# A change to a kernel

A Trainium2 kernel in raw Bass. Each change is traced through the code before it is run; then its result is given, and at the end why.

## The inputs

From the reference program:

~~~python
kernel_name = 'mk_adaln_d1_jaxref_r8_78a280'
~~~

The reference program's inputs, by name, type and shape:

~~~text
L0_attn_x: float32 [16, 256, 128]
L0_attn_time_decay: float32 [1, 1, 128]
L0_attn_time_first: float32 [1, 1, 128]
L0_attn_time_mix_k: float32 [1, 1, 128]
L0_attn_time_mix_v: float32 [1, 1, 128]
L0_attn_time_mix_r: float32 [1, 1, 128]
L0_attn_Wk: float32 [128, 128]
L0_attn_Wv: float32 [128, 128]
L0_attn_Wr: float32 [128, 128]
L0_attn_Wo: float32 [128, 128]
L0_ffn_gate_w: float32 [8, 128]
L0_ffn_w1: float32 [8, 512, 128]
L0_ffn_w2: float32 [8, 128, 512]
L0_ffn_w3: float32 [8, 512, 128]
L0_c: float32 [16, 128]
L0_wmod: float32 [128, 768]
~~~

## The kernel

This version passes the check below. Parts that the changes do not touch are left out, as marked.

~~~python
from contextlib import ExitStack
import concourse.bass as bass
from concourse import mybir
F32 = mybir.dt.float32
BF16 = mybir.dt.bfloat16
I32 = mybir.dt.int32
U32 = mybir.dt.uint32
ALU = mybir.AluOpType
ACT = mybir.ActivationFunctionType
AX_X = mybir.AxisListType.X
P = 128
B, T, C = 16, 256, 128
TOKENS = B * T
E, F = 8, 512
FB = F // P
CHUNK = 512
SEQS = CHUNK // T
TILES = CHUNK // P
NCH = TOKENS // CHUNK
PAIRT = 2 * TILES
REGION = TOKENS + P
DUMMY = E * REGION
# ... lines 23 to 29 stand in the diff
EPS = 1e-5
JITTER2 = 0.02
assert (2 * TOKENS + E * (P - 1)) // P <= NT and NT % RING == 0
def bc(ap, axis, n):
    u = ap.unsqueeze(axis)
    shape = list(u.shape)
    shape[axis] = n
    return u.to_broadcast(shape)
def block_program(nc, x_d, par_d, wproj_d, gatew_d, w1_d, w3_d, w2_d, cT_d, wmod_d, out_d):
    with ExitStack() as ctx:
        def sb(name, shape, dt=F32):
            return ctx.enter_context(nc.sbuf_tensor(name, shape, dt))
        sems = {}
        def S(name):
            if name not in sems:
                sems[name] = ctx.enter_context(nc.semaphore(name))
            return sems[name]
        rows_d = nc.dram_tensor("expert_rows", [DUMMY + P, ROW], F32, kind="Internal").ap()
        y_d = nc.dram_tensor("choice_rows", [2 * TOKENS, C], F32, kind="Internal").ap()
        gates_d = nc.dram_tensor("gate_scratch", [B, 2 * C], F32, kind="Internal").ap()
        bank = [ctx.enter_context(nc.psum_tensor(f"bank{i}", [P, 512], F32)) for i in range(8)]
        pK, pV, pR, pXn, pXn2, pBack, pAttn, pSmall = bank
        pGate, pUp, pHt, pXt, pY = bank[0:2], bank[2:4], bank[4:6], bank[6], bank[7]
        pLogit = pSmall[:, 0:TILES * E]
        pRank = pSmall[:, 64:64 + PAIRT * E]
        pCount = pSmall[:, 192:192 + E]
        ident = sb("ident", [P, P])
        before = sb("before", [P, P], BF16)
        ones = sb("ones", [P, P], BF16)
        ones8 = sb("ones8", [P, E])
        eps = sb("eps", [P, 1])
        par = sb("par", [P, 5])
        wproj = sb("wproj", [P, 4, C])
        wnow = sb("wnow", [P, 3, C])
        wprev = sb("wprev", [P, 3, C])
# ... lines 65 to 72 left out
        wmod = sb("wmod", [P, 6 * C])
        mods = sb("mods", [P, 4, B])
        gsign = sb("gsign", [B, 2 * C])
        gabs = sb("gabs", [B, 2 * C])
        graw = sb("graw", [B, 2 * C])
        gone = sb("gone", [B, 2 * C])
        gfix = sb("gfix", [B, 2 * C])
        gates = sb("gates", [P, B, 2, C])
# ... lines 81 to 86 stand in the diff
        thr = sb("thr", [P, TOKENS // P])
        pcol = sb("pcol", [P, 2])
        ids = sb("ids", [P, 2, TOKENS // P], I32)
        padrow = sb("padrow", [P, ROW])
        xs = sb("xs", [P, TOKENS // P, C])
        bn1 = sb("bn1", [P, TILES, 6])
# ... lines 93 to 109 stand in the diff
        sa_ = sb("state_a", [P, CHUNK + 1])
        sb_ = sb("state_b", [P, CHUNK + 1])
        num0 = sb("num0", [P, CHUNK])
        num = sb("num", [P, CHUNK])
        den0 = sb("den0", [P, CHUNK])
        den1 = sb("den1", [P, CHUNK])
        den = sb("den", [P, CHUNK])
        rabs = sb("rabs", [P, CHUNK])
        rexp = sb("rexp", [P, CHUNK])
        lden = sb("lden", [P, CHUNK])
# ... lines 120 to 126 stand in the diff
        pick = sb("pick", [P, 2, PAIRT, E])
        pbest = sb("pbest", [P, 2, PAIRT])
        hot = sb("hot", [P, 2, PAIRT, E])
        hots = sb("hots", [P, PAIRT, E], BF16)
        dif = sb("dif", [P, 2, PAIRT, E])
        mag = sb("mag", [P, 2, PAIRT, E])
        lim = sb("lim", [P, 2, PAIRT, E])
        keep = sb("keep", [P, 2, PAIRT, E])
        dexp = sb("dexp", [P, 2, PAIRT, E])
        kexp = sb("kexp", [P, 2, PAIRT, E])
        ksum = sb("ksum", [P, 2, PAIRT])
        base = sb("base", [P, E])
        pos = sb("pos", [P, PAIRT, E])
        hpos = sb("hpos", [P, 2, PAIRT, E])
        slot = sb("slot", [P, 2, PAIRT], I32)
# ... lines 142 to 146 left out
        padidx = sb("padidx", [P, E], I32)
# ... lines 148 to 155 left out
        table = sb("table", [1, 2, NT], I32)
        X = [sb(f"X{i}", [P, ROW]) for i in range(RING)]
        xT = [sb(f"xT{i}", [P, P]) for i in range(2)]
        sg = [sb(f"sg{i}", [P, F]) for i in range(2)]
        hh = [sb(f"hh{i}", [P, F]) for i in range(2)]
# ... lines 161 to 181 stand in the diff
            cut = 2 * TILES
            sp.dma_start(xs[:, 0:cut, :], xv[:, 0:cut, :]).then_inc(S("x_head"), 16)
            sp.dma_start(cT[:], cT_d).then_inc(S("cond_loaded"), 16)
            sp.dma_start(wmod[:], wmod_d).then_inc(S("cond_loaded"), 16)
            sp.dma_start(par[:], par_d).then_inc(S("par_loaded"), 16)
            sp.dma_start(wproj[:], wproj_d).then_inc(S("par_loaded"), 16)
            sp.dma_start(xs[:, cut:, :], xv[:, cut:, :]).then_inc(S("x_rest"), 16)
            sp.dma_start(gatew[:], gatew_d).then_inc(S("gatew_loaded"), 16)
            sp.wait_ge(S("gfix_ready"), 1)
            sp.dma_start(gates_d, gfix[:]).then_inc(S("gates_stored"), 16)
            sp.wait_ge(S("gates_stored"), 16)
            sp.dma_start(gates[:].rearrange("p b g c -> p (b g c)"),
                         gates_d.rearrange("b g -> (b g)").partition_broadcast(P)).then_inc(S("gates_loaded"), 16)
            sp.wait_ge(S("padrow_ready"), 2)
            sp.dma_start(rows_d[DUMMY:DUMMY + P, :], padrow[:]).then_inc(S("dummy_stored"), 16)
            sp.dma_start(w1[:], w1_d).then_inc(S("experts_loaded"), 16)
            sp.dma_start(w3[:], w3_d).then_inc(S("experts_loaded"), 16)
# ... lines 199 to 206 stand in the diff
                sp.dma_start(X[b][:], rows_d[bass.ds(row, P), :]).then_inc(S(f"tile_loaded{b}"), 16)
            for b in range(RING):
                load_tile(b, b)
            with sp.Fori(1, NT // RING, 1) as i:
                for b in range(RING):
                    sp.wait_ge(S(f"y_landed{b}"), i * 16)
                    load_tile(i * RING + b, b)
            for b in range(RING):
                sp.wait_ge(S(f"y_landed{b}"), 16 * NT // RING)
            yv = y_d.rearrange("(g k p) c -> p g k c", g=2, p=P)
            for c in range(NCH):
                for g in range(2):
                    sp.dma_start(ych[g][:, c * TILES:(c + 1) * TILES, :],
                                 yv[:, g, c * TILES:(c + 1) * TILES, :]).then_inc(S(f"y_loaded{c}"), 16)
            ov = out_d.rearrange("b (h p) c -> p (b h) c", p=P)
            for c in range(NCH):
                sp.wait_ge(S("out_ready"), c + 1)
                sp.dma_start(ov[:, c * TILES:(c + 1) * TILES, :],
                             xs[:, c * TILES:(c + 1) * TILES, :]).then_inc(S("out_stored"), 16)
            sp.wait_ge(S("out_stored"), 16 * NCH)
        @block.gpsimd
        def _(pool):
            pool.memset(ident[:], 0.0).then_inc(S("blank"), 1)
            pool.memset(before[:], 1.0).then_inc(S("blank"), 1)
            pool.memset(ones[:], 1.0).then_inc(S("ones_ready"), 1)
# ... lines 232 to 234 left out
            pool.affine_select(out=before[:], in_=before[:], compare_op=ALU.is_gt, fill=0.0, base=0,
                               pattern=[[1, P]], channel_multiplier=-1).then_inc(S("before_ready"), 1)
            fl = dict(allow_small_or_imprecise_dtypes=True)
            pool.iota(prio[:], [[-1, E]], base=E, channel_multiplier=0, **fl).then_inc(S("tables"), 1)
# ... lines 239 to 244 left out
            pool.iota(ids[:], [[TOKENS, 2], [P, TOKENS // P]], base=0, channel_multiplier=1).then_inc(S("ids_ready"), 1)
            pool.memset(padrow[:], 0.0).then_inc(S("padrow_ready"), 1)
            pool.wait_ge(S("padrow_ready"), 1)
            pool.iota(padrow[:, C:C + 1].bitcast(I32), [[0, 1]], base=NOWHERE, channel_multiplier=0)\
# ... lines 249 to 251 left out
            pool.tensor_tensor(wog[:], bc(wproj[:, 3, :], 1, B), gates[:, :, 0, :], ALU.mult)\
                .then_inc(S("wog_ready"), 1)
# ... lines 254 to 282 stand in the diff
                    rows_d, bass.IndirectOffsetOnAxis(ap=padidx[:, e:e + 1].bitcast(U32), axis=0),
                    padrow[:], None).then_inc(S("pads_landed"), 16)
            with pool.Fori(0, NT // RING, 1) as i:
                for b in range(RING):
                    pool.wait_ge(S("y_ready"), i * RING + (b + 1))
                    settle(pool)
                    pool.indirect_dma_start(
                        y_d, bass.IndirectOffsetOnAxis(ap=X[b][:, C:C + 1].bitcast(U32), axis=0), yy[b][:], None,
                        bounds_check=2 * TOKENS - 1, oob_is_err=False).then_inc(S(f"y_landed{b}"), 16)
        @block.tensor
        def _(pe):
            pe.wait_ge(S("cond_loaded"), 32)
            pe.wait_ge(S("csilu_ready"), 1)
            for n, j in enumerate((0, 1, 3, 4)):
                pe.matmul(pAttn[:, n * B:(n + 1) * B], wmod[:, j * C:(j + 1) * C], csilu[:], start=True, stop=True)
            for n, j in enumerate((2, 5)):
                m = pe.matmul(pBack[0:B, n * C:(n + 1) * C], csilu[:], wmod[:, j * C:(j + 1) * C],
# ... lines 300 to 302 left out
            def turn1(c, first=False):
                pe.wait_ge(S("xn_ready"), c + 1)
                if not first:
                    pe.wait_ge(S("hT_ready"), c)
                for k in range(TILES):
                    m = pe.transpose(pXn[:, k * P:(k + 1) * P], xn[:, k, :], ident[:])
                m.then_inc(S("xnT_ready"), 1)
            def project(c, n, dst, done):
                pe.matmul(seq2(dst[:]), wnow[:, n, :], hT[:, :, 1:], start=True, stop=False)
                pe.matmul(seq2(dst[:]), wprev[:, n, :], hT[:, :, 0:T], start=False, stop=True).then_inc(S(done), 1)
            def proj_k(c, first=False):
                pe.wait_ge(S("hT_ready"), c + 1)
                if not first:
                    pe.wait_ge(S("z_ready"), c)
                project(c, 0, pK, "k_ready")
            def proj_v(c, first=False):
                if not first:
                    pe.wait_ge(S("vprods_ready"), c)
                project(c, 1, pV, "v_ready")
            def proj_r(c, first=False):
# ... lines 323 to 371 stand in the diff
            proj_v(0, first=True)
            proj_r(0, first=True)
            pe.wait_ge(S("gatew_loaded"), 16)
# ... lines 375 to 387 stand in the diff
            m.then_inc(S("planT_ready"), 1)
            pe.wait_ge(S("table_ready"), 1)
            pe.wait_ge(S("experts_loaded"), 48)
            def turn_x(j, b, u, first=False):
# ... lines 392 to 394 left out
                pe.transpose(pXt[:, 0:P], X[b][:, 0:C], ident[:]).then_inc(S("tile_turned"), 1)
            def gate_up(j, b, first=False):
                off = pe.value_load(table[0:1, 1, bass.ds(j, 1)], min_val=0, max_val=(E - 1) * F)
# ... lines 398 to 400 left out
                pe.matmul(pGate[b % 2][:], xT[b % 2][:], w1[:, bass.ds(off, F)], start=True, stop=True)\
                    .then_inc(S("gate_ready"), 1)
                pe.matmul(pUp[b % 2][:], xT[b % 2][:], w3[:, bass.ds(off, F)], start=True, stop=True)\
# ... lines 404 to 422 left out
            def tile_step(s, b):
                flat = isinstance(s, int)
# ... lines 425 to 441 left out
        def _(act):
            act.preload_act_table_set("natural_log_exp_and_others")
            act.wait_ge(S("cond_loaded"), 32)
            act.activation(cexp[:], cT[:], ACT.Exp, scale=-1.0).then_inc(S("cexp_ready"), 1)
            act.wait_ge(S("par_loaded"), 32)
            act.activation(edecay[:], par[:, 0:1], ACT.Exp).then_inc(S("edecay_ready"), 1)
            act.wait_ge(S("eps_ready"), 1)
            def inv_std(c, mv, lnv, rstd, moments, logged, ready):
                act.wait_ge(S(moments), c + 1)
                act.activation(lnv[:], mv[:, :, 1], ACT.Ln, bias=eps[:, 0:1]).then_inc(S(logged), 1)
                act.wait_ge(S(logged), c + 1)
                act.activation(rstd[:], lnv[:], ACT.Exp, scale=-0.5).then_inc(S(ready), 1)
            def std1(c):
# ... lines 455 to 460 stand in the diff
                    act.wait_ge(S("r_ready"), c)
                for s in range(SEQS):
                    m = act.activation(hT[:, s, 1:], pXn[:, s * T:(s + 1) * T], ACT.Identity,
                                       scale=mods[:, 1, bass.ds(c * SEQS + s, 1)],
                                       bias=mods[:, 0, bass.ds(c * SEQS + s, 1)])
                m.then_inc(S("hT_ready"), 1)
            def modulate2(c):
                act.wait_ge(S("xn2T_ready"), c + 1)
                for s in range(SEQS):
                    m = act.activation(h2T[:, s * T:(s + 1) * T], pXn2[:, s * T:(s + 1) * T], ACT.Identity,
# ... lines 471 to 525 stand in the diff
                if not first:
                    act.wait_ge(S("up_ready"), j - 1)
                act.activation(xT[b % 2][:], pXt[:, 0:P], ACT.Copy).then_inc(S("xT_ready"), 1)
# ... lines 529 to 533 left out
            def weigh(j, b):
                act.wait_ge(S("down_ready"), j + 1)
                act.activation(yy[b][:], pY[:, 0:C], ACT.Copy, scale=X[b][:, C + 1:C + 2]).then_inc(S("y_ready"), 1)
            def tile_step(s, b):
                flat = isinstance(s, int)
                if not flat or s < NT:
                    silu(s, b, first=flat and s < 2)
                if not flat or s + 1 < NT:
                    take_x(s + 1, (b + 1) % RING, first=flat and s < 1)
                if not flat or s >= 2:
# ... lines 544 to 553 left out
        def _(dve):
# ... lines 555 to 559 left out
            dve.memset(ones8[:], 1.0).then_inc(S("edges_ready"), 1)
# ... lines 561 to 563 left out
            dve.reciprocal(cinv[:], cinv[:]).then_inc(S("cond"), 1)
            dve.wait_ge(S("cond"), 2)
            dve.tensor_tensor(csilu[:], cT[:], cinv[:], ALU.mult).then_inc(S("csilu_ready"), 1)
            def stats(c, bn, mv, told, ready):
                for k in range(TILES):
                    m = dve.bn_stats(bn[:, k, :], xs[:, bass.ds(c * TILES + k, 1), :])
                m.then_inc(S(told), 1)
                dve.wait_ge(S(told), c + 1)
                settle(dve)
                for k in range(TILES):
                    m = dve.bn_aggr(mv[:, k, :], bn[:, k, :])
                m.then_inc(S(ready), 1)
            def stats1(c):
# ... lines 577 to 598 stand in the diff
                m = dve.tensor_scalar_add(mods[:, m_, :], mp[:, m_, :], one)
            m.then_inc(S("mods_fixed"), 1)
            gp = pBack[0:B, 0:2 * C]
            dve.tensor_scalar(gsign[:], gp, 0.0, 2.0, ALU.is_ge, ALU.mult).then_inc(S("gate_parts"), 1)
            dve.tensor_copy(graw[:], gp).then_inc(S("gate_parts"), 1)
            dve.wait_ge(S("gate_parts"), 2)
            dve.scalar_tensor_tensor(gabs[:], graw[:], -1.0, graw[:], ALU.mult, ALU.max).then_inc(S("gate_parts"), 1)
            dve.tensor_scalar_add(gone[:], gsign[:], -1.0).then_inc(S("gate_parts"), 1)
            dve.wait_ge(S("gate_parts"), 4)
            dve.scalar_tensor_tensor(gfix[:], gabs[:], 0.25, gone[:], ALU.max, ALU.mult).then_inc(S("gfix_ready"), 1)
            dve.wait_ge(S("par_loaded"), 32)
            for n in range(3):
# ... lines 611 to 621 stand in the diff
                for s in range(SEQS):
                    m = dve.tensor_tensor_scan(pmax[:, s, 1:], wdecay[:, 0:1].to_broadcast([P, T]),
                                               pK[:, s * T:(s + 1) * T], NEG, ALU.add, ALU.max)
# ... lines 625 to 642 stand in the diff
                dve.wait_ge(S("a_ready"), c + 1)
                dve.tensor_tensor(num0[:], e1, sa_[:, 0:CHUNK], ALU.mult).then_inc(S("num0_ready"), 1)
                dve.wait_ge(S("den0_ready"), c + 1)
                dve.tensor_tensor(den1[:], den0[:], e2, ALU.add).then_inc(S("den1_ready"), 1)
                dve.wait_ge(S("num0_ready"), c + 1)
                dve.wait_ge(S("vprods_ready"), c + 1)
                dve.tensor_tensor(num[:], num0[:], ev[:], ALU.add).then_inc(S("num_ready"), 1)
                dve.wait_ge(S("den1_ready"), c + 1)
# ... lines 651 to 702 stand in the diff
                    dve.tensor_tensor(xc, xc, til(pAttn[:]), ALU.add).then_inc(S("x1_ready"), 1)
# ... lines 704 to 741 stand in the diff
                m.then_inc(S("plan_step"), 1)
                dve.wait_ge(S("plan_step"), made[0])
            dve.tensor_scalar(padidx[:], base[:], pcol[:, 0:1], None, ALU.add).then_inc(S("pads_ready"), 1)
            link(dve.tensor_tensor(cnt[:], base[:], ereg[:], ALU.subtract))
            link(dve.tensor_tensor(more[:], bc(cnt[:], 2, TOKENS // P), bc(thr[:], 1, E), ALU.is_gt))
            link(dve.tensor_reduce(ntile[:], more[:], AX_X, ALU.add))
            link(dve.tensor_tensor_scan(tend[:], ones8[:], ntile[:], 0.0, ALU.mult, ALU.add))
            link(dve.tensor_tensor(tstart[:], tend[:], ntile[:], ALU.subtract))
            link(dve.tensor_scalar(started[:], tstart[:], pcol[:, 0:1], None, ALU.is_le))
            link(dve.tensor_scalar(ended[:], tend[:], pcol[:, 0:1], None, ALU.is_le))
            link(dve.tensor_tensor(inside[:], started[:], ended[:], ALU.subtract))
            link(dve.scalar_tensor_tensor(rbase[:], tstart[:], -float(P), ereg[:], ALU.mult, ALU.add))
            link(dve.tensor_scalar(rowv[:], rbase[:], pcol[:, 1:2], None, ALU.add))
            link(dve.tensor_tensor(prod[:, 0, :], inside[:], rowv[:], ALU.mult))
            link(dve.tensor_tensor(prod[:, 1, :], inside[:], eoff[:], ALU.mult))
            link(dve.tensor_reduce(sums[:], prod[:], AX_X, ALU.add))
            dve.tensor_copy(plan[:, 1:2], sums[:, 1:2])
            dve.scalar_tensor_tensor(plan[:, 0:1], ended[:, E - 1:E], float(DUMMY), sums[:, 0:1],
                                     ALU.mult, ALU.add).then_inc(S("plan_ready"), 1)
# ... lines 761 to 763 left out
            def hidden(j, b, first=False):
# ... lines 765 to 768 left out
                dve.tensor_tensor(hh[b % 2][:], sg[b % 2][:], pUp[b % 2][:], ALU.mult).then_inc(S("h_ready"), 1)
# ... lines 770 to 778 left out
            with dve.Fori(0, NT // RING - 1, 1) as i:
                for u in range(RING):
                    hidden(i * RING + (RING + u), u)
                    take_h(i * RING + (RING + u - 1), (u + RING - 1) % RING)
# ... lines 783 to 798 stand in the diff
    import numpy as np
    import concourse.bacc as bacc
    from concourse.bass_utils import run_bass_kernel_spmd
    a = np.asarray
    arrays = {
        "x": a(L0_attn_x),
        "par": np.stack([a(v).reshape(-1) for v in (L0_attn_time_decay, L0_attn_time_first, L0_attn_time_mix_k,
# ... lines 806 to 810 left out
        "w2": a(L0_ffn_w2).reshape(E, C, FB, P).transpose(3, 0, 2, 1).reshape(P, E * F),
# ... lines 812 to 822 left out
~~~

## The check

Each version is built for the chip and then run in the instruction-level simulator with its race detector on. The run must end, and the outputs must be finite and agree with the reference within bounds. A version can fail by a data race, a semaphore race, a deadlock, NaN or inf, wrong values, a read of memory that it has not written, or a refusal by the build. The simulator fills memory that was never written with NaN and refuses most reads of bytes that still belong to an earlier tile.

## Change 1, to the kernel above

~~~diff
--- before.py
+++ after.py
@@ -23,7 +23,7 @@
 ROW = C + 2
 NT = 72
 RING = 8
-PAIR_DMAS = 16 * 2 * TILES
+PAIR_DMAS = 16 * 2 * PAIRT
 NEG = -1e38
 DROP = -3e38
 NOWHERE = 1 << 20
@@ -81,6 +81,7 @@
         wog = sb("wog", [P, B, C])
         edecay = sb("edecay", [P, 1])
         wdecay = sb("wdecay", [P, 1])
+        first_neg = sb("first_neg", [P, 1])
         prio = sb("prio", [P, E])
         ereg = sb("ereg", [P, E])
         eoff = sb("eoff", [P, E])
@@ -93,17 +94,18 @@
         mv1 = sb("mv1", [P, TILES, 2])
         lnv1 = sb("lnv1", [P, TILES])
         rstd1 = sb("rstd1", [P, TILES])
+        shift1 = sb("shift1", [P, TILES])
         bn2 = sb("bn2", [P, TILES, 6])
         mv2 = sb("mv2", [P, TILES, 2])
         lnv2 = sb("lnv2", [P, TILES])
         rstd2 = sb("rstd2", [P, TILES])
+        shift2 = sb("shift2", [P, TILES])
         xn = sb("xn", [P, TILES, C])
         xn2 = sb("xn2", [P, TILES, C])
         hT = sb("hT", [P, SEQS, T + 1])
         h2T = sb("h2T", [P, CHUNK])
         pmax = sb("pmax", [P, SEQS, T + 1])
         z = sb("z", [P, CHUNK])
-        arg = sb("arg", [P, 4, CHUNK])
         fac = sb("fac", [P, 4, CHUNK])
         fv = sb("fv", [P, CHUNK])
         ev = sb("ev", [P, CHUNK])
@@ -120,7 +122,7 @@
         garg = sb("garg", [P, CHUNK])
         gfac = sb("gfac", [P, CHUNK])
         yT = sb("yT", [P, CHUNK])
-        hrow = sb("hrow", [P, 2, 2, TILES, ROW])
+        hrow = sb("hrow", [P, 2, 2, 2, TILES, ROW])
         LL = sb("LL", [P, 2, PAIRT, E])
         top = sb("top", [P, 2, PAIRT])
         eq = sb("eq", [P, 2, PAIRT, E])
@@ -161,21 +163,27 @@
         hhT = [sb(f"hhT{i}", [P, F]) for i in range(2)]
         yy = [sb(f"yy{i}", [P, C]) for i in range(RING)]
         ych = [w[:].rearrange("p (k c) -> p k c", c=C) for w in (w1, w3)]
-        fsum = sb("fsum", [P, 2, TILES, C])
-        fgat = sb("fgat", [P, 2, TILES, C])
-        f1, e1, f2, e2 = (fac[:, i, :] for i in range(4))
+        f1, f2, e1, e2 = (fac[:, i, :] for i in range(4))
         seq2 = lambda ap: ap.rearrange("p (s t) -> p s t", s=SEQS)
         til = lambda ap: ap.rearrange("p (k c) -> p k c", k=TILES)
         def settle(eng):
             eng.sem_inc(S(f"settled_{eng.engine.name}"), 1)
         block = ctx.enter_context(nc.Block())
-        def front(eng, step):
-            step(0, 0)
-            with eng.Fori(0, (NCH - 2) // 2, 1) as i:
-                step(i * 2 + 1, 1)
-                step(i * 2 + 2, 0)
-            step(NCH - 1, 1)
-            step(NCH, 0)
+        def front(step):
+            step.loop = 0
+            for c in range(2):
+                step(c)
+            with step.engine.Fori(0, (NCH - 4) // 2, 1) as i:
+                step.loop = i
+                step(i * 2 + 2)
+                step(i * 2 + 3, odd=True)
+            for c in range(NCH - 2, NCH + 1):
+                step(c, odd=c == NCH - 1)
+        def step_kind(c):
+            flat = isinstance(c, int)
+            return flat and c == 0, not flat or c < NCH - 1, not flat or c < NCH - 2, not flat or c < NCH
+        def pair_of(c, loop, odd):
+            return (c - 3) // 2 if isinstance(c, int) else loop
         @block.sync
         def _(sp):
             xv = x_d.rearrange("b (h p) c -> p (b h) c", p=P)
@@ -199,8 +207,7 @@
             sp.dma_start(w2[:], w2_d).then_inc(S("experts_loaded"), 16)
             sp.wait_ge(S("dummy_stored"), 16)
             sp.wait_ge(S("pads_landed"), 16 * E)
-            sp.wait_ge(S("rows_landed0"), PAIR_DMAS * NCH // 2)
-            sp.wait_ge(S("rows_landed1"), PAIR_DMAS * NCH // 2)
+            sp.wait_ge(S("rows_landed"), PAIR_DMAS * NCH // 2)
             sp.wait_ge(S("table_ready"), 1)
             def load_tile(j, b):
                 row = sp.value_load(table[0:1, 0, bass.ds(j, 1)], min_val=0, max_val=DUMMY)
@@ -254,29 +261,26 @@
             pool.wait_ge(S("ids_ready"), 1)
             def address(q):
                 for h in range(2):
-                    pool.tensor_copy(hrow[:, h, :, :, C].bitcast(I32),
-                                     ids[:, :, bass.ds(q * PAIRT + h * TILES, TILES)]).then_inc(S(f"dest_ready{h}"), 1)
-            def scatter(q):
-                for h in range(2):
-                    pool.wait_ge(S(f"dest_ready{h}"), q + 1)
+                    m = pool.tensor_copy(hrow[:, q % 2, h, :, :, C].bitcast(I32),
+                                         ids[:, :, q * PAIRT + h * TILES:q * PAIRT + (h + 1) * TILES])
+                m.then_inc(S("dest_ready"), 1)
+            address(0)
+            address(1)
+            for q in range(NCH // 2):
                 pool.wait_ge(S("slots_ready"), q + 1)
                 pool.wait_ge(S("rows_ready"), q * 2 + 2)
-                settle(pool)
+                if q == 0:
+                    pool.wait_ge(S("dest_ready"), 2)
                 for h in range(2):
                     for k in range(TILES):
                         for g in range(2):
                             t = h * TILES + k
                             pool.indirect_dma_start(
                                 rows_d, bass.IndirectOffsetOnAxis(ap=slot[:, g, t:t + 1].bitcast(U32), axis=0),
-                                hrow[:, h, g, k, :], None).then_inc(S(f"rows_landed{h}"), 16)
-            address(0)
-            with pool.Fori(0, NCH // 2 - 1, 1) as q:
-                scatter(q)
-                for h in range(2):
-                    pool.wait_ge(S(f"rows_landed{h}"), q * PAIR_DMAS + PAIR_DMAS)
-                settle(pool)
-                address(q + 1)
-            scatter(NCH // 2 - 1)
+                                hrow[:, q % 2, h, g, k, :], None).then_inc(S("rows_landed"), 16)
+                if q + 2 < NCH // 2:
+                    pool.wait_ge(S("rows_landed"), PAIR_DMAS * (q + 1))
+                    address(q + 2)
             pool.wait_ge(S("pads_ready"), 1)
             for e in range(E):
                 pool.indirect_dma_start(
@@ -323,49 +327,51 @@
                 if not first:
                     pe.wait_ge(S("garg_ready"), c)
                 project(c, 2, pR, "r_ready")
-            def step(c, parity):
-                is0 = isinstance(c, int) and c == 0
-                last = isinstance(c, int) and c >= NCH - 1
-                ends = isinstance(c, int) and c == NCH
-                if not last:
+            def ranks(q):
+                pe.wait_ge(S("hots_ready"), q + 1)
+                hv = hots[:].rearrange("p t e -> p (t e)")
+                pe.matmul(pRank, before[:], hv, start=True, stop=False)
+                for d in range(1, PAIRT):
+                    m = pe.matmul(pRank[:, d * E:], ones[:], hv[:, 0:(PAIRT - d) * E],
+                                  start=False, stop=d == PAIRT - 1)
+                for t in range(PAIRT):
+                    m = pe.matmul(pCount, ones[:], hots[:, t, :], start=t == 0, stop=t == PAIRT - 1)
+                m.then_inc(S("ranks_ready"), 1)
+            def step(c, odd=False):
+                is0, has1, has2, has = step_kind(c)
+                if has1:
                     turn1(c + 1)
+                    proj_k(c + 1)
                 if not is0:
                     pe.wait_ge(S("xn2_ready"), c)
                     for k in range(TILES):
                         m = pe.transpose(pXn2[:, k * P:(k + 1) * P], xn2[:, k, :], ident[:])
                     m.then_inc(S("xn2T_ready"), 1)
-                if not last:
-                    proj_k(c + 1)
+                if odd:
+                    ranks(pair_of(c, step.loop, odd))
+                if has1:
+                    proj_v(c + 1)
                 if not is0:
                     pe.wait_ge(S("h2T_ready"), c)
                     for k in range(TILES):
                         m = pe.matmul(pLogit[:, k * E:(k + 1) * E], h2T[:, k * P:(k + 1) * P], gatew[:],
                                       start=True, stop=True)
                     m.then_inc(S("logits_ready"), 1)
+                    if not (isinstance(c, int) and c == 1):
+                        pe.wait_ge(S("rows_ready"), c - 1)
                     for k in range(TILES):
                         m = pe.transpose(pBack[:, k * P:(k + 1) * P], h2T[:, k * P:(k + 1) * P], ident[:])
                     m.then_inc(S("back_ready"), 1)
-                if not last:
-                    proj_v(c + 1)
+                if has1:
                     proj_r(c + 1)
-                if not ends:
+                if has:
                     pe.wait_ge(S("yT_ready"), c + 1)
                     for k in range(TILES):
                         m = pe.matmul(pAttn[:, k * P:(k + 1) * P], yT[:, k * P:(k + 1) * P],
                                       wog[:, bass.ds(c * SEQS + k // (TILES // SEQS), 1), :],
                                       start=True, stop=True)
                     m.then_inc(S("attn_ready"), 1)
-                if parity == 0 and not is0:
-                    q1 = c // 2 if isinstance(c, int) else step.pairs + 1
-                    pe.wait_ge(S("hots_ready"), q1)
-                    hv = hots[:].rearrange("p t e -> p (t e)")
-                    pe.matmul(pRank, before[:], hv, start=True, stop=False)
-                    for d in range(1, PAIRT):
-                        m = pe.matmul(pRank[:, d * E:], ones[:], hv[:, 0:(PAIRT - d) * E],
-                                      start=False, stop=d == PAIRT - 1)
-                    for t in range(PAIRT):
-                        m = pe.matmul(pCount, ones[:], hots[:, t, :], start=t == 0, stop=t == PAIRT - 1)
-                    m.then_inc(S("ranks_ready"), 1)
+            step.engine = pe
             pe.wait_ge(S("proj_ready"), 1)
             turn1(0, first=True)
             proj_k(0, first=True)
@@ -375,13 +381,8 @@
             pe.wait_ge(S("wog_ready"), 1)
             pe.wait_ge(S("before_ready"), 1)
             pe.wait_ge(S("ones_ready"), 1)
-            step(0, 0)
-            with pe.Fori(0, (NCH - 2) // 2, 1) as i:
-                step.pairs = i
-                step(i * 2 + 1, 1)
-                step(i * 2 + 2, 0)
-            step(NCH - 1, 1)
-            step(NCH, 0)
+            front(step)
+            ranks(NCH // 2 - 1)
             pe.wait_ge(S("plan_ready"), 1)
             for n in range(2):
                 m = pe.transpose(pSmall[0:1, 256 + n * NT:256 + (n + 1) * NT], plan[0:NT, n:n + 1], ident[0:NT, 0:NT])
@@ -455,6 +456,27 @@
                 inv_std(c, mv1, lnv1, rstd1, "moments1_ready", "lnv1_ready", "rstd1_ready")
             def std2(c):
                 inv_std(c, mv2, lnv2, rstd2, "moments2_ready", "lnv2_ready", "rstd2_ready")
+            def norm(c, dst, rstd, shift, ready):
+                for k in range(TILES):
+                    m = act.activation(dst[:, k, :], xs[:, bass.ds(c * TILES + k, 1), :], ACT.Identity,
+                                       scale=rstd[:, k:k + 1], bias=shift[:, k:k + 1])
+                m.then_inc(S(ready), 1)
+            def norm1(c):
+                act.wait_ge(S("shift1_ready"), c + 1)
+                norm(c, xn, rstd1, shift1, "xn_ready")
+            def norm2(c):
+                act.wait_ge(S("shift2_ready"), c + 1)
+                norm(c, xn2, rstd2, shift2, "xn2_ready")
+            def decay_factors(c, pos, z_ready):
+                plus, minus = ((edecay[:, 0:1], wdecay[:, 0:1]), (par[:, 1:2], first_neg[:, 0:1]))[pos]
+                if pos == 0:
+                    act.wait_ge(S("z_ready"), c + 1)
+                act.activation(fac[:, 2 * pos, :], z[:], ACT.Relu, bias=plus)
+                act.activation(fac[:, 2 * pos + 1, :], z[:], ACT.Relu, scale=-1.0, bias=minus)\
+                    .then_inc(S("args_ready"), 1)
+                act.wait_ge(S("args_ready"), c * 2 + (pos + 1))
+                act.activation(fac[:, 2 * pos:2 * pos + 2, :], fac[:, 2 * pos:2 * pos + 2, :], ACT.Exp, scale=-1.0)\
+                    .then_inc(S("facs_ready"), 1)
             def modulate1(c, first=False):
                 act.wait_ge(S("xnT_ready"), c + 1)
                 if not first:
@@ -471,55 +493,59 @@
                                        scale=mods[:, 3, bass.ds(c * SEQS + s, 1)],
                                        bias=mods[:, 2, bass.ds(c * SEQS + s, 1)])
                 m.then_inc(S("h2T_ready"), 1)
-            def step(c, parity):
-                is0 = isinstance(c, int) and c == 0
-                last = isinstance(c, int) and c >= NCH - 1
-                ends = isinstance(c, int) and c == NCH
-                if not last:
-                    std1(c + 1)
+            def step(c, odd=False):
+                is0, has1, has2, has = step_kind(c)
+                if has1:
+                    norm1(c + 1)
+                if has:
+                    decay_factors(c, 0, "z_ready")
                 if not is0:
                     std2(c - 1)
-                if not ends:
-                    act.wait_ge(S("args_ready"), c * 2 + 1)
-                    act.activation(fac[:, 0:2, :], arg[:, 0:2, :], ACT.Exp, scale=-1.0).then_inc(S("facs_ready"), 1)
-                    act.wait_ge(S("args_ready"), c * 2 + 2)
-                    act.activation(fac[:, 2:4, :], arg[:, 2:4, :], ACT.Exp).then_inc(S("facs_ready"), 1)
+                if has:
+                    decay_factors(c, 1, "z_ready")
+                if not is0:
+                    norm2(c - 1)
+                if has1:
+                    modulate1(c + 1)
+                if has:
                     act.wait_ge(S("r_ready"), c + 1)
                     act.activation(rabs[:], pR[:], ACT.Abs).then_inc(S("rabs_ready"), 1)
                     act.wait_ge(S("rabs_ready"), c + 1)
                     act.activation(rexp[:], rabs[:], ACT.Exp, scale=-1.0).then_inc(S("rexp_ready"), 1)
-                if not last:
-                    modulate1(c + 1)
                 if not is0:
                     modulate2(c - 1)
-                if not ends:
+                if odd:
+                    likely(pair_of(c, step.loop, odd))
+                if has:
                     act.wait_ge(S("den_ready"), c + 1)
                     act.activation(lden[:], den[:], ACT.Ln).then_inc(S("lden_ready"), 1)
-                if not is0:
-                    act.wait_ge(S("back_ready"), c)
-                    half = (parity + 1) % 2
-                    sent = (c - 1) // 2 if isinstance(c, int) else step.pairs
-                    act.wait_ge(S(f"dest_ready{half}"), sent + 1)
-                    for g in range(2):
-                        m = act.activation(hrow[:, half, g, :, 0:C], til(pBack[:]), ACT.Copy)
-                    m.then_inc(S("rows_ready"), 1)
-                if not ends:
                     act.wait_ge(S("garg_ready"), c + 1)
                     act.activation(gfac[:], garg[:], ACT.Exp).then_inc(S("gfac_ready"), 1)
-                if parity == 0 and not is0:
-                    q1 = c // 2 if isinstance(c, int) else step.pairs + 1
-                    act.wait_ge(S("dif_ready"), q1)
-                    act.activation(dexp[:], dif[:], ACT.Exp).then_inc(S("dexp_ready"), 1)
+                if has2:
+                    std1(c + 2)
+                if not is0:
+                    flat = isinstance(c, int)
+                    pair = (c - 1) // 2 if flat else step.loop + int(odd)
+                    half = (c - 1) % 2 if flat else int(not odd)
+                    parity = pair % 2 if flat else step.loop * -1 + 1 if odd else step.loop
+                    act.wait_ge(S("back_ready"), c)
+                    act.wait_ge(S("dest_ready"), pair + 1)
+                    for g in range(2):
+                        m = act.activation(hrow[:, bass.ds(parity, 1), half, g, :, 0:C].squeeze(1), til(pBack[:]),
+                                           ACT.Copy)
+                    m.then_inc(S("rows_ready"), 1)
+            def likely(q):
+                act.wait_ge(S("dif_ready"), q + 1)
+                act.activation(dexp[:], dif[:], ACT.Exp).then_inc(S("dexp_ready"), 1)
+            step.engine = act
             std1(0)
+            norm1(0)
             act.wait_ge(S("mods_fixed"), 1)
             modulate1(0, first=True)
-            step(0, 0)
-            with act.Fori(0, (NCH - 2) // 2, 1) as i:
-                step.pairs = i
-                step(i * 2 + 1, 1)
-                step(i * 2 + 2, 0)
-            step(NCH - 1, 1)
-            step(NCH, 0)
+            std1(1)
+            act.wait_ge(S("edges_ready"), 1)
+            front(step)
+            likely(NCH // 2 - 1)
             act.preload_act_table(ACT.Silu)
             def take_x(j, b, first=False):
                 act.wait_ge(S("tile_turned"), j + 1)
@@ -577,22 +603,19 @@
                 stats(c, bn1, mv1, "stats1", "moments1_ready")
             def stats2(c):
                 stats(c, bn2, mv2, "stats2", "moments2_ready")
-            def norm(c, dst, mv, rstd, ready):
-                for k in range(TILES):
-                    m = dve.tensor_scalar(dst[:, k, :], xs[:, bass.ds(c * TILES + k, 1), :], mv[:, k, 0:1],
-                                          rstd[:, k:k + 1], ALU.subtract, ALU.mult)
-                m.then_inc(S(ready), 1)
-            def norm1(c, first=False):
-                dve.wait_ge(S("rstd1_ready"), c + 1)
-                if not first:
-                    dve.wait_ge(S("xnT_ready"), c)
-                norm(c, xn, mv1, rstd1, "xn_ready")
-            def norm2(c):
-                dve.wait_ge(S("rstd2_ready"), c + 1)
-                norm(c, xn2, mv2, rstd2, "xn2_ready")
+            def shift(c, sh, mv, rstd, known, ready):
+                dve.wait_ge(S(known), c + 1)
+                dve.scalar_tensor_tensor(sh[:], mv[:, :, 0], -1.0, rstd[:], ALU.mult, ALU.mult)\
+                    .then_inc(S(ready), 1)
+            def shift1_(c, first=False):
+                if not first:
+                    dve.wait_ge(S("xn_ready"), c)
+                shift(c, shift1, mv1, rstd1, "rstd1_ready", "shift1_ready")
+            def shift2_(c):
+                shift(c, shift2, mv2, rstd2, "rstd2_ready", "shift2_ready")
             dve.wait_ge(S("x_head"), 16)
             stats1(0)
-            norm1(0, first=True)
+            shift1_(0, first=True)
             dve.wait_ge(S("mods_ready"), 1)
             mp = pAttn[:, 0:4 * B].rearrange("p (m b) -> p m b", m=4)
             for m_, one in ((0, 0.0), (1, 1.0), (2, 0.0), (3, 1.0)):
@@ -611,11 +634,14 @@
                 m = dve.tensor_scalar(wnow[:, n, :], wproj[:, n, :], par[:, 2 + n:3 + n], None, ALU.mult)
             m.then_inc(S("wnow_ready"), 1)
             dve.wait_ge(S("edecay_ready"), 1)
+            dve.tensor_scalar(first_neg[:], par[:, 1:2], -1.0, None, ALU.mult).then_inc(S("wdecay_ready"), 1)
             dve.tensor_scalar(wdecay[:], edecay[:], -1.0, None, ALU.mult).then_inc(S("wdecay_ready"), 1)
             dve.wait_ge(S("wnow_ready"), 1)
             dve.tensor_tensor(wprev[:], wproj[:, 0:3, :], wnow[:], ALU.subtract).then_inc(S("proj_ready"), 1)
+            stats1(1)
+            shift1_(1)
             dve.wait_ge(S("edges_ready"), 1)
-            dve.wait_ge(S("wdecay_ready"), 1)
+            dve.wait_ge(S("wdecay_ready"), 2)
             dve.wait_ge(S("tables"), 7)
             def decay_args(c):
                 dve.wait_ge(S("k_ready"), c + 1)
@@ -625,18 +651,14 @@
                 m.then_inc(S("pmax_ready"), 1)
                 dve.wait_ge(S("pmax_ready"), c + 1)
                 dve.tensor_tensor(seq2(z[:]), seq2(pK[:]), pmax[:, :, 0:T], ALU.subtract).then_inc(S("z_ready"), 1)
-                dve.wait_ge(S("z_ready"), c + 1)
-                dve.tensor_scalar(arg[:, 0, :], z[:], edecay[:, 0:1], 0.0, ALU.add, ALU.max)
-                dve.tensor_scalar(arg[:, 1, :], z[:], par[:, 1:2], 0.0, ALU.add, ALU.max).then_inc(S("args_ready"), 1)
-                dve.tensor_scalar(arg[:, 2, :], z[:], edecay[:, 0:1], 0.0, ALU.add, ALU.min)
-                dve.tensor_scalar(arg[:, 3, :], z[:], par[:, 1:2], 0.0, ALU.add, ALU.min).then_inc(S("args_ready"), 1)
             def recur(c):
-                dve.wait_ge(S("facs_ready"), c * 2 + 2)
+                dve.wait_ge(S("facs_ready"), c * 2 + 1)
                 dve.wait_ge(S("v_ready"), c + 1)
                 dve.tensor_tensor(fv[:], f2, pV[:], ALU.mult).then_inc(S("fv_ready"), 1)
                 dve.tensor_tensor_scan(sb_[:, 1:], f1, f2, 0.0, ALU.mult, ALU.add).then_inc(S("b_ready"), 1)
                 dve.wait_ge(S("fv_ready"), c + 1)
                 dve.tensor_tensor_scan(sa_[:, 1:], f1, fv[:], 0.0, ALU.mult, ALU.add).then_inc(S("a_ready"), 1)
+                dve.wait_ge(S("facs_ready"), c * 2 + 2)
                 dve.tensor_tensor(ev[:], e2, pV[:], ALU.mult).then_inc(S("vprods_ready"), 1)
                 dve.wait_ge(S("b_ready"), c + 1)
                 dve.tensor_tensor(den0[:], e1, sb_[:, 0:CHUNK], ALU.mult).then_inc(S("den0_ready"), 1)
@@ -651,52 +673,60 @@
                 dve.wait_ge(S("rexp_ready"), c + 1)
                 dve.scalar_tensor_tensor(den[:], rexp[:], 1.0, den1[:], ALU.add, ALU.mult).then_inc(S("den_ready"), 1)
             ROUTE = 18
-            def route(q, c1):
-                n = [0]
+            def route_link(q, at):
+                n = [at]
                 def link(m):
                     n[0] += 1
                     m.then_inc(S("route_step"), 1)
                     dve.wait_ge(S("route_step"), q * ROUTE + n[0])
-                L1, L2 = LL[:, 0], LL[:, 1]
-                def choose(g):
-                    link(dve.tensor_reduce(top[:, g, :], LL[:, g], AX_X, ALU.max))
-                    link(dve.tensor_tensor(eq[:, g], LL[:, g], bc(top[:, g, :], 2, E), ALU.is_equal))
-                    link(dve.tensor_tensor(pick[:, g], eq[:, g], bc(prio[:], 1, PAIRT), ALU.mult))
-                    link(dve.tensor_reduce(pbest[:, g, :], pick[:, g], AX_X, ALU.max))
-                    link(dve.tensor_tensor(hot[:, g], pick[:, g], bc(pbest[:, g, :], 2, E), ALU.is_equal))
-                choose(0)
-                link(dve.scalar_tensor_tensor(L2, hot[:, 0], DROP, L1, ALU.mult, ALU.add))
-                choose(1)
+                return link
+            flat2 = lambda t: t[:].rearrange("p g t e -> p (g t) e")
+            topb = bc(top[:].rearrange("p g t -> p (g t)"), 2, E)
+            L1, L2 = LL[:, 0], LL[:, 1]
+            def choose(q, g):
+                link = route_link(q, 5 * g)
+                if g:
+                    link(dve.scalar_tensor_tensor(L2, hot[:, 0], DROP, L1, ALU.mult, ALU.add))
+                link(dve.tensor_reduce(top[:, g, :], LL[:, g], AX_X, ALU.max))
+                link(dve.tensor_tensor(eq[:, g], LL[:, g], bc(top[:, g, :], 2, E), ALU.is_equal))
+                link(dve.tensor_tensor(pick[:, g], eq[:, g], bc(prio[:], 1, PAIRT), ALU.mult))
+                link(dve.tensor_reduce(pbest[:, g, :], pick[:, g], AX_X, ALU.max))
+                link(dve.tensor_tensor(hot[:, g], pick[:, g], bc(pbest[:, g, :], 2, E), ALU.is_equal))
+                if not g:
+                    return
                 dve.tensor_tensor(hots[:], hot[:, 0], hot[:, 1], ALU.add).then_inc(S("hots_ready"), 1)
-                flat = lambda t: t[:].rearrange("p g t e -> p (g t) e")
-                topb = bc(top[:].rearrange("p g t -> p (g t)"), 2, E)
-                dve.tensor_tensor(flat(dif), flat(LL), topb, ALU.subtract).then_inc(S("dif_ready"), 1)
-                link(dve.scalar_tensor_tensor(flat(mag), flat(LL), -1.0, flat(LL), ALU.mult, ALU.max))
-                link(dve.tensor_tensor(flat(lim), flat(mag), topb, ALU.max))
+                dve.tensor_tensor(flat2(dif), flat2(LL), topb, ALU.subtract).then_inc(S("dif_ready"), 1)
+                link(dve.scalar_tensor_tensor(flat2(mag), flat2(LL), -1.0, flat2(LL), ALU.mult, ALU.max))
+                link(dve.tensor_tensor(flat2(lim), flat2(mag), topb, ALU.max))
                 dve.wait_ge(S("dif_ready"), q + 1)
-                link(dve.scalar_tensor_tensor(flat(keep), flat(lim), -JITTER2, flat(dif), ALU.mult, ALU.is_le))
-                dve.wait_ge(S("dexp_ready"), q + 1)
-                link(dve.tensor_tensor(kexp[:], keep[:], dexp[:], ALU.mult))
-                link(dve.tensor_reduce(ksum[:], kexp[:], AX_X, ALU.add))
-                for h in range(2):
-                    dve.wait_ge(S(f"dest_ready{h}"), q + 1)
-                for h in range(2):
-                    dve.reciprocal(hrow[:, h, :, :, C + 1], ksum[:, :, h * TILES:(h + 1) * TILES])
+                link(dve.scalar_tensor_tensor(flat2(keep), flat2(lim), -JITTER2, flat2(dif), ALU.mult, ALU.is_le))
+            def place(q):
+                link = route_link(q, 14)
+                if isinstance(q, int) and q == NCH // 2 - 1:
+                    dve.wait_ge(S("rows_landed"), PAIR_DMAS * q)
+                else:
+                    dve.wait_ge(S("dest_ready"), q + 2)
                 dve.wait_ge(S("ranks_ready"), q + 1)
                 link(dve.tensor_tensor(pos[:], pRank.rearrange("p (t e) -> p t e", e=E), bc(base[:], 1, PAIRT),
                                        ALU.add))
                 dve.tensor_tensor(base[:], base[:], pCount, ALU.add).then_inc(S("ranks_read"), 1)
                 link(dve.tensor_tensor(hpos[:], hot[:], bc(pos[:], 1, 2), ALU.mult))
+                dve.wait_ge(S("dexp_ready"), q + 1)
+                link(dve.tensor_tensor(kexp[:], keep[:], dexp[:], ALU.mult))
+                link(dve.tensor_reduce(ksum[:], kexp[:], AX_X, ALU.add))
+                settle(dve)
+                parity = q % 2 if isinstance(q, int) else q
+                for h in range(2):
+                    dve.reciprocal(hrow[:, bass.ds(parity, 1), h, :, :, C + 1].squeeze(1),
+                                   ksum[:, :, h * TILES:(h + 1) * TILES])
                 with nc.allow_low_precision(reason="row numbers are whole and under 2**24"):
                     dve.tensor_reduce(slot[:], hpos[:], AX_X, ALU.add).then_inc(S("slots_ready"), 1)
                 dve.wait_ge(S("ranks_read"), q + 1)
-                assert n[0] == ROUTE
-            def step(c, parity):
-                is0 = isinstance(c, int) and c == 0
-                last = isinstance(c, int) and c >= NCH - 1
-                ends = isinstance(c, int) and c == NCH
-                if not last:
-                    stats1(c + 1)
+            def step(c, odd=False):
+                is0, has1, has2, has = step_kind(c)
+                q = pair_of(c, step.loop, odd)
+                if has:
+                    decay_args(c)
                 if not is0:
                     dve.wait_ge(S("attn_ready"), c)
                     xc = xs[:, bass.ds((c - 1) * TILES, TILES), :]
@@ -704,38 +734,43 @@
                     dve.wait_ge(S("x1_ready"), c)
                     settle(dve)
                     stats2(c - 1)
-                if not ends:
-                    decay_args(c)
-                if not last:
-                    norm1(c + 1)
-                if not is0:
-                    norm2(c - 1)
-                if not ends:
+                if odd:
+                    choose(q, 0)
+                if not is0:
+                    shift2_(c - 1)
+                if odd:
+                    choose(q, 1)
+                if has:
                     recur(c)
+                if odd:
+                    place(q)
+                if is0:
+                    dve.wait_ge(S("x_rest"), 16)
+                if has2 and not odd:
+                    stats1(c + 2)
+                if has:
                     dve.wait_ge(S("lden_ready"), c + 1)
                     dve.scalar_tensor_tensor(garg[:], pR[:], 0.0, lden[:], ALU.min, ALU.subtract)\
                         .then_inc(S("garg_ready"), 1)
                 if not is0:
-                    half = (parity + 1) % 2
+                    half = (c - 1) % 2 if isinstance(c, int) else int(not odd)
                     dve.wait_ge(S("logits_ready"), c)
                     dve.tensor_copy(LL[:, 0, half * TILES:(half + 1) * TILES, :],
                                     pLogit.rearrange("p (t e) -> p t e", e=E)).then_inc(S("logits_read"), 1)
+                if has2 and odd:
+                    stats1(c + 2)
+                if has:
+                    dve.wait_ge(S("gfac_ready"), c + 1)
+                    dve.tensor_tensor(yT[:], num[:], gfac[:], ALU.mult).then_inc(S("yT_ready"), 1)
+                if has2:
+                    shift1_(c + 2)
+                if not is0:
                     dve.wait_ge(S("logits_read"), c)
-                if not ends:
-                    dve.wait_ge(S("gfac_ready"), c + 1)
-                    if not is0:
-                        dve.wait_ge(S("attn_ready"), c)
-                    dve.tensor_tensor(yT[:], num[:], gfac[:], ALU.mult).then_inc(S("yT_ready"), 1)
-                if parity == 0 and not is0:
-                    route(c // 2 - 1 if isinstance(c, int) else step.pairs, c)
-            step(0, 0)
-            dve.wait_ge(S("x_rest"), 16)
-            with dve.Fori(0, (NCH - 2) // 2, 1) as i:
-                step.pairs = i
-                step(i * 2 + 1, 1)
-                step(i * 2 + 2, 0)
-            step(NCH - 1, 1)
-            step(NCH, 0)
+            step.engine = dve
+            front(step)
+            for g in range(2):
+                choose(NCH // 2 - 1, g)
+            place(NCH // 2 - 1)
             made = [0]
             def link(m):
                 made[0] += 1
@@ -783,16 +818,15 @@
             take_h(NT - 1, NT - 1)
             for c in range(NCH):
                 ks = slice(c * TILES, (c + 1) * TILES)
-                b = c % 2
+                y0, y1 = (y[:, ks, :] for y in ych)
                 dve.wait_ge(S(f"y_loaded{c}"), 32)
-                dve.tensor_tensor(fsum[:, b], ych[0][:, ks, :], ych[1][:, ks, :], ALU.add).then_inc(S("fsum"), 1)
-                dve.wait_ge(S("fsum"), c + 1)
+                dve.tensor_tensor(y0, y0, y1, ALU.add).then_inc(S("ysum"), 1)
+                dve.wait_ge(S("ysum"), c + 1)
                 gb = bc(gates[:, c * SEQS:(c + 1) * SEQS, 1, :], 2, TILES // SEQS)
-                dve.tensor_tensor(fgat[:, b].rearrange("p (s k) c -> p s k c", s=SEQS),
-                                  fsum[:, b].rearrange("p (s k) c -> p s k c", s=SEQS), gb, ALU.mult)\
-                    .then_inc(S("fgat"), 1)
-                dve.wait_ge(S("fgat"), c + 1)
-                dve.tensor_tensor(xs[:, ks, :], xs[:, ks, :], fgat[:, b], ALU.add).then_inc(S("out_ready"), 1)
+                y0s = y0.rearrange("p (s k) c -> p s k c", s=SEQS)
+                dve.tensor_tensor(y0s, y0s, gb, ALU.mult).then_inc(S("ygated"), 1)
+                dve.wait_ge(S("ygated"), c + 1)
+                dve.tensor_tensor(xs[:, ks, :], xs[:, ks, :], y0, ALU.add).then_inc(S("out_ready"), 1)
 def kernel(L0_attn_x, L0_attn_time_decay, L0_attn_time_first, L0_attn_time_mix_k, L0_attn_time_mix_v,
            L0_attn_time_mix_r, L0_attn_Wk, L0_attn_Wv, L0_attn_Wr, L0_attn_Wo, L0_ffn_gate_w, L0_ffn_w1,
            L0_ffn_w2, L0_ffn_w3, L0_c, L0_wmod):
~~~

### Trace

**1. The hunks.**
- `PAIR_DMAS` goes from 128 to 16·2·8 = 256.
- New buffers are `first_neg`, `shift1`, `shift2`. `arg`, `fsum` and `fgat` go. `hrow` gains a parity axis, and `fac` is now ordered f1, f2, e1, e2.
- `front` runs steps 0 and 1 flat, loops twice over c = 2..5, then runs 6, 7 (odd) and 8 flat.
- SP and Pool use one `rows_landed` and one `dest_ready`. The Pool scatter loop is static over q = 0..3.
- PE gets `ranks(q)` in odd steps and a new `rows_ready` wait before `pBack`.
- ACT takes over `norm1`, `norm2` and `decay_factors`. DVE gets `shift`, `choose` and `place`.
- The tail works in place in `ych`.

**2. Counts.** One q issues 2·4·2 = 16 DMAs of 16, so 256 = `PAIR_DMAS`. SP waits for 256·8//2 = 1024, the total. `pair_of` gives 0 and 1 for c = 3, 5 (loop i) and (7−3)//2 = 2 for c = 7; q = 3 follows `front`. Route links are 5 in `choose(q,0)`, 9 in `choose(q,1)` and 4 in `place`, which makes 18 = `ROUTE`. ACT's parity for c = 1..8 is 0,0,1,1,0,0,1,1: c=2 gives i=0, c=3 gives 1−0=1, c=4 gives 1, c=5 gives 0. These match `pair % 2`.

**3. `rows_landed` on Pool.** The wait for 256 comes before q=1's DMAs are issued, and the wait for 512 before q=2's. After q=2 there is no Pool wait, since `q + 2 < 4` is false. q=3's DMAs need `slots_ready` ≥ 4, which DVE raises only after `dve.wait_ge(S("rows_landed"), PAIR_DMAS * q)` = 768 in `place(3)`. So each threshold is met by one set of DMAs only.

**4. `dest_ready` increments.** `address(0)` and `address(1)` each increment once, taking it to 1 and then 2. `address(2)` follows `rows_landed` ≥ 256 and takes it to 3. `address(3)` follows 512 and takes it to 4. Only the last copy of each pair carries the increment. The Trainium skill (GPSIMD Engine Reference) says each Q7 core keeps to its own 16 partitions and moves on after finishing its share, so the second copy's completion covers the first.

**5. Do scatters 2 and 3 see column C from `address(2)` and `address(3)`?** Pool waits `dest_ready` only `if q == 0`, and the old `settle(pool)` is gone.
- For q=2, `place(1)` waits `dest_ready` ≥ 3 and `slots_ready` 3 comes later on DVE.
- For q=3, `place(2)` (int, not the last) waits ≥ 4.
- ACT also waits `pair + 1` before the rows that Pool waits on through `rows_ready`.

Both routes order the copy's completion before the DMA.

**6. Is `slot` overwritten under running scatters?** `place(1)` waits `dest_ready` ≥ 3, which follows `rows_landed` ≥ 256. `place(2)` waits ≥ 4, after 512. `place(3)` waits 768 directly. `place(0)` has no earlier reader. The reciprocal into `hrow[parity]` is covered by the same waits. ACT's rows for pair 2 (c=5, `dest_ready` ≥ 3) and pair 3 (c=7, ≥ 4) follow the landing of pairs 0 and 1.

**7. Deadlock around that chain.** ACT at the end of step 5 needs `address(2)`, which needs scatter 0. Scatter 0 needs `place(0)` (DVE step 3) and `rows_ready` 2 (ACT step 2). DVE's `place(1)` in step 5 needs the same. `place(2)` in step 7 needs scatter 1, which needs `place(1)` and ACT step 4. All of these lie earlier.

**8. One step across engines, c=3.**
- ACT `norm1(4)` needs `shift1_ready` 5, raised at the end of DVE step 2 (`shift1_(c + 2)`). PE `turn1(4)` follows.
- `proj_k(4)` needs `hT_ready` 5 from `modulate1(4)`. Before that ACT runs `std2(2)` and `norm2(2)`, fed by DVE `stats2(2)` and `shift2_(2)`, which need `attn_ready` 3 from PE step 2.
- PE `ranks(0)` needs `hots_ready` from `choose(0,1)`, which comes before `recur(3)`. `place(0)` needs `ranks_ready` and `likely(0)`.
- ACT reaches `likely` after `modulate2(2)`, whose `xn2T_ready` PE raises ahead of `ranks`.
- `proj_v(4)` needs `vprods_ready` 4 from `recur(3)`, and ACT's `Ln` needs `den_ready` from the same call.

The waits form no cycle. The prelude `stats1(1)`, `std1(1)`, `shift1_(1)` comes after `mods_fixed` on DVE, and chunks 0 and 1 lie inside `x_head`. `x_rest` is waited before `stats1(2)`.

**9. Moved norms, write after read.**
- `xn`: `norm1(c+1)` lost the `xnT_ready` wait, but ACT's own earlier `modulate1(c)` waited `xnT_ready` c+1. `xn2` is covered the same way by `modulate2`.
- `shift1`: `shift1_(c)` waits `xn_ready` c.
- `rstd1`: `std1(c+2)` overwrites what `norm1(c+1)` read earlier on ACT. In steps, ACT has waited `xnT_ready`, which follows `xn_ready`. In the prelude `modulate1(0)` does the same before `std1(1)`.
- `mv1`: `stats1(c+2)` waits on its own `bn_stats` before `bn_aggr`, and those follow the earlier shift on DVE.
- `xs` chunk c: DVE's in-place add at step c+1 follows `attn_ready`, far behind `norm1(c)`.

**10. `fac` and `z`.** ACT rewrites f1 and f2 after `z_ready` c+1, which DVE raises after `recur(c-1)` and after waiting on its links. The Relu pair carries one `args_ready` increment, and the in-place `Exp` waits on it. The Trainium skill (PSUM — Partial Sum Buffer) gives ScalarE's queue as strict FIFO. `z` is rewritten in `decay_args(c+1)` after `recur(c)` waited `facs_ready` 2c+2, the last ACT read. Values: exp(−relu(z+e)) = f1, and exp(−relu(−z−e)) = exp(min(z+e,0)) = f2 with `wdecay` = −e. e1 and e2 follow with `first_neg`. ACT's reads of `wdecay` and `first_neg` come after `z_ready`, behind `wait_ge(S("wdecay_ready"), 2)`. Both increments come from DVE.

**11. Bank 7 (`pSmall`), shared by PE and DVE.** In step 3 PE writes `ranks(0)` and then the logits.
- DVE's read of the previous logits completed at `logits_read` (end of step 2), before `hots_ready`.
- PE's logit matmul follows `proj_v(4)`, which waits `vprods_ready` 4. That is raised inside `recur(3)`, before `place(0)`.
- `place(0)` reads `pRank` and `pCount` after `ranks_ready`. The logit matmul waits for `h2T_ready` 3 and `vprods_ready` 4, and neither follows those reads.

So PE writes `pLogit` (columns 0..31) while DVE may read columns 64..127 and 192..199 of the same bank on all partitions.

**12. Does another line close it?** Between `ranks` and the logit matmuls PE waits only those two semaphores. `ranks_read` is waited on by DVE alone. DVE waits `logits_ready` only after `place`. In the old order the ranks came last in the step, and the next logits waited `h2T_ready`, which descended from DVE's `norm2` after `route`. The Trainium skill (PSUM — Partial Sum Buffer) states that a TensorE write and a VectorE read in one bank × quadrant collide even on disjoint columns. The pair is unordered in steps 3, 5 and 7.

**13. Remaining places.** `pBack` is guarded by `rows_ready` c−1. `LL` is rewritten at the end of step 3 after `choose` finished its links. The tail's in-place adds are chained by `ysum` and `ygated`. SBUF use falls: `arg` frees 8 KiB and `fsum`/`fgat` free 8 KiB, against 8320 bytes added to `hrow`.

**14. Weighing.** Counts, values and waits hold. The one open fault is the unordered bank-7 pair of step 11, first met at c=3: PE's `pLogit` matmuls against DVE's `pRank`/`pCount` reads. The columns are disjoint, so a report depends on the detector flagging bank overlap, possibly only when the two overlap in time. The forecast is a data race through a PSUM bank conflict, with a pass as the alternative.

Verdict before the run: it fails with a data race (chance of passing: 36 in 100).

### Result

The version failed with a data race.

~~~text
PsumBankConflict: PSUM bank conflict (core 0): PE WRITE(bank7) and the earlier DVE READ(bank7) both use PSUM bank 7, partitions 0-31, and nothing orders them: the earlier instruction is DVE instruction #173 and engine PE is only synchronized with DVE instructions through #166.
Prior Instruction I-3981 : DVE TensorTensor wait:S[route_step]>=R[DVE_tmp_3978] out=[dt.float32@base_set:[[8, 128], [1, 8]]] in=[dt.float32@base_set:[[8, 128], [1, 8]], dt.float32@bank7_set+192:[[512, 128], [1, 8]]] op=AluOpType.add  update:S[ranks_read]++1
Current Instruction I-919 :  PE Matmult wait:S[h2T_ready]>=R[PE_tmp_822] out=[dt.float32@bank7_set:[[512, 128], [1, 8]]] in=[dt.float32@gatew_set:[[8, 128], [1, 8]], dt.float32@h2T_set:[[512, 128], [1, 128]]] start_tensor_calc=True stop_tensor_calc=True tile_size=(128, 128) tile_position=(0, 0) 
~~~

## Trying a fix

Steps 11 and 12 already found this fault: I-3981 is the DVE `base` add reading `pCount` (bank 7, column 192), I-919 the PE logit matmul. A repair must give PE a wait on `ranks_read` in odd steps; there it leaves the early `ranks` in place.

~~~diff
--- before.py
+++ after.py
@@ -354,4 +354,6 @@
                 if not is0:
                     pe.wait_ge(S("h2T_ready"), c)
+                    if odd:
+                        pe.wait_ge(S("ranks_read"), pair_of(c, step.loop, odd) + 1)
                     for k in range(TILES):
                         m = pe.matmul(pLogit[:, k * E:(k + 1) * E], h2T[:, k * P:(k + 1) * P], gatew[:],
~~~

The `base` add raises `ranks_read` after the linked `pRank` read, so the wait puts both reads before the logit matmuls of c = 3, 5 and 7. The risk is a deadlock, but `place` reaches that add without this step's logits: its `dest_ready` needs only older scatters, and `recur` only earlier projections. In the steps, PE's other writes to `pSmall` follow DVE's earlier reads through `hots_ready`, `vprods_ready` or `h2T_ready`. A second fault hidden behind the first stop remains possible. Chance of passing: 83 in 100.

The patched version passed the check.

The pass bears out the missing order; the patched version was not run on a chip. The patch cures the fault and gives up the overlap of `place`'s bank-7 reads with PE's logits and later work in that step. The forecast's "`recur` only earlier projections" is too narrow: ACT's `modulate1(c + 1)`, ahead of `r_ready`, needs this step's `turn1`. The forecast's "must" is too strict as well: moving `ranks` behind the logit matmuls would also order them; it is untested.

## Why change 1 failed

The rule is in the page cited in step 12: two engines in one bank × quadrant at once collide even on disjoint columns, with an error status and wrong reads. A chip would be harmed whenever the two overlap (not run). Before the change the next logits waited on `h2T_ready`, behind DVE's `norm2` after `route`, and that order kept these reads and writes apart.

The trace in hindsight. Steps 11 and 12 decided it: they named the unordered pair. The result settles step 14's doubt, since the detector flags unordered use of a bank on disjoint columns. Steps 7 and 8 found no cycle of waits; the patched version's pass, with one wait more on PE, shows no deadlock in the simulator.

To carry over. When a change moves a matmul within an engine's step, list every slice that shares its PSUM bank and check that any two accesses by different engines to one bank and 32-partition quadrant are ordered, directly or through a chain, in both directions: here the later PE write had to follow DVE's last read. Disjoint columns give no protection.
